# Reordering the one-time setup work (DCA keys and values, affine columns, FFN scales, output bias) across the first two pipeline trips on ScalarE, VectorE and TensorE

A Trainium2 kernel in raw Bass, reviewed for correctness before it was run.

## The reference

~~~python
import numpy as np
import jax
import jax.numpy as jnp
def _softmax(x, axis=-1):
    return jax.nn.softmax(x, axis=axis)
def _gelu(x):
    return jax.nn.gelu(x, approximate=True)
def _silu(x):
    return jax.nn.silu(x)
def _sigmoid(x):
    return jax.nn.sigmoid(x)
def _layernorm(x, axis=-1, eps=1e-05):
    m = jnp.mean(x, axis=axis, keepdims=True)
    v = jnp.var(x, axis=axis, keepdims=True)
    return (x - m) / jnp.sqrt(v + eps)
def _scatter_add(tgt, idx, src, axis=0):
    return tgt.at[idx].add(src)
def _segment_sum(src, seg, n):
    return jax.ops.segment_sum(src, seg, n)
kernel_name = 'mk_xattn_ffn_d1_seqx_r4_77ce2e'
def setup_inputs(seed: int=0):
    np.random.seed(seed)
    _w = jnp.asarray
    def _rec_inputs():
        import jax
        import jax.numpy as jnp
        _rk = jax.random.key(seed)
        x = 7.22e-05 + 1 * jax.random.normal(jax.random.fold_in(_rk, 1), (16, 128, 512), jnp.float32)
        _lenS = 128 - jax.random.randint(jax.random.fold_in(_rk, 7), (16,), 0, max(1, 128 // 4) + 1, jnp.int32)
        _lenS2 = 128 - jax.random.randint(jax.random.fold_in(_rk, 8), (16,), 0, max(1, 128 // 4) + 1, jnp.int32)
        _ctx_1024P = jax.random.normal(jax.random.fold_in(_rk, 11), (16, 16, 256), jnp.float32)
        _ctx_1024c = jax.random.dirichlet(jax.random.fold_in(_rk, 511), 0.3 * jnp.ones((16,), jnp.float32), (16, 128))
        _ctx_1024t = jnp.einsum('bsk,bkd->bsd', _ctx_1024c, _ctx_1024P)
        _ctx_1024t = _ctx_1024t * jax.lax.rsqrt(jnp.mean(jnp.square(_ctx_1024t)) + 1e-12) * 0.953939
        ctx_1024 = -0.000673644 + 1.00013 * (_ctx_1024t + 0.3 * jax.random.normal(jax.random.fold_in(_rk, 611), (16, 128, 256), jnp.float32))
        return (x, ctx_1024)
    x, ctx_1024 = _rec_inputs()
    def _L0_xattn_setup():
        import jax, jax.numpy as jnp
        import numpy as np
        B, S1, S2, DCA = (2, 512, 256, 16)
        QDIM, KDIM, H = (512, 256, 16)
        HD = QDIM // H
        SCALE = HD ** (-0.5)
        EPS = 1e-06
        DCA_WEIGHT = 1.0
        def _ln(t, w, b):
            m = jnp.mean(t, axis=-1, keepdims=True)
            v = jnp.var(t, axis=-1, keepdims=True)
            return (t - m) * jax.lax.rsqrt(v + EPS) * w + b
        def _attn(q, k, v):
            s = jnp.einsum('bhqd,bhkd->bhqk', q, k) * SCALE
            p = jax.nn.softmax(s, axis=-1)
            return jnp.einsum('bhqk,bhkd->bhqd', p, v)
        key = jax.random.key(seed)
        ks = jax.random.split(key, 8)
        w = lambda k, shape: jax.random.normal(k, shape, jnp.float32) * 0.02
        return {'x': jax.random.normal(ks[0], (B, S1, QDIM), jnp.float32), 'y': jax.random.normal(ks[1], (B, S2 + DCA, KDIM), jnp.float32), 'Wq': w(ks[2], (QDIM, QDIM)), 'bq': jnp.zeros((QDIM,), jnp.float32), 'Wk': w(ks[3], (KDIM, QDIM)), 'bk': jnp.zeros((QDIM,), jnp.float32), 'Wv': w(ks[4], (KDIM, QDIM)), 'bv': jnp.zeros((QDIM,), jnp.float32), 'Wkv_dca': w(ks[5], (KDIM, 2 * QDIM)), 'bkv_dca': jnp.zeros((2 * QDIM,), jnp.float32), 'qn_w': jnp.ones((HD,), jnp.float32), 'qn_b': jnp.zeros((HD,), jnp.float32), 'kn_w': jnp.ones((HD,), jnp.float32), 'kn_b': jnp.zeros((HD,), jnp.float32), 'kn_dca_w': jnp.ones((HD,), jnp.float32), 'kn_dca_b': jnp.zeros((HD,), jnp.float32), 'Wo': w(ks[6], (QDIM, QDIM)), 'bo': jnp.zeros((QDIM,), jnp.float32)}
    _L0_xattn_all = _L0_xattn_setup()
    _L0_xattn_in = {k: v for k, v in _L0_xattn_all.items() if k in ('Wq', 'bq', 'Wk', 'bk', 'Wv', 'bv', 'Wkv_dca', 'bkv_dca', 'qn_w', 'qn_b', 'kn_w', 'kn_b', 'kn_dca_w', 'kn_dca_b', 'Wo', 'bo')}
    del _L0_xattn_all
    def _L0_ffn_setup():
        import jax, jax.numpy as jnp
        import numpy as np
        LHS_BITS = 8
        RHS_BITS = 8
        def fake_quant(x, bits, axes):
            qmax = 2.0 ** (bits - 1) - 1.0
            amax = jnp.max(jnp.abs(x), axis=axes, keepdims=True)
            scale = jnp.where(amax > 0, amax / qmax, jnp.ones_like(amax))
            q = jnp.clip(jnp.round(x / scale), -qmax, qmax) * scale
            return x + jax.lax.stop_gradient(q - x)
        key = jax.random.key(seed)
        k1, k2, k3 = jax.random.split(key, 3)
        B, S, D, F = (4, 512, 512, 512)
        x = jax.random.normal(k1, (B, S, D), dtype=jnp.float32)
        kernel = jax.random.normal(k2, (D, F), dtype=jnp.float32) * (1.0 / np.sqrt(D))
        bias = jax.random.normal(k3, (F,), dtype=jnp.float32) * 0.02
        return {'x': x, 'kernel': kernel, 'bias': bias}
    _L0_ffn_all = _L0_ffn_setup()
    _L0_ffn_in = {k: v for k, v in _L0_ffn_all.items() if k in ('kernel', 'bias')}
    del _L0_ffn_all
    return {'x': x, 'ctx_1024': ctx_1024, 'L0_xattn_Wq': _L0_xattn_in['Wq'], 'L0_xattn_bq': _L0_xattn_in['bq'], 'L0_xattn_Wk': _L0_xattn_in['Wk'], 'L0_xattn_bk': _L0_xattn_in['bk'], 'L0_xattn_Wv': _L0_xattn_in['Wv'], 'L0_xattn_bv': _L0_xattn_in['bv'], 'L0_xattn_Wkv_dca': _L0_xattn_in['Wkv_dca'], 'L0_xattn_bkv_dca': _L0_xattn_in['bkv_dca'], 'L0_xattn_qn_w': _L0_xattn_in['qn_w'], 'L0_xattn_qn_b': _L0_xattn_in['qn_b'], 'L0_xattn_kn_w': _L0_xattn_in['kn_w'], 'L0_xattn_kn_b': _L0_xattn_in['kn_b'], 'L0_xattn_kn_dca_w': _L0_xattn_in['kn_dca_w'], 'L0_xattn_kn_dca_b': _L0_xattn_in['kn_dca_b'], 'L0_xattn_Wo': _L0_xattn_in['Wo'], 'L0_xattn_bo': _L0_xattn_in['bo'], 'L0_ffn_kernel': _L0_ffn_in['kernel'], 'L0_ffn_bias': _L0_ffn_in['bias']}
def reference(x, ctx_1024, L0_xattn_Wq, L0_xattn_bq, L0_xattn_Wk, L0_xattn_bk, L0_xattn_Wv, L0_xattn_bv, L0_xattn_Wkv_dca, L0_xattn_bkv_dca, L0_xattn_qn_w, L0_xattn_qn_b, L0_xattn_kn_w, L0_xattn_kn_b, L0_xattn_kn_dca_w, L0_xattn_kn_dca_b, L0_xattn_Wo, L0_xattn_bo, L0_ffn_kernel, L0_ffn_bias):
    import jax
    import jax.numpy as jnp
    def _L0_xattn_ref(x, y, Wq, bq, Wk, bk, Wv, bv, Wkv_dca, bkv_dca, qn_w, qn_b, kn_w, kn_b, kn_dca_w, kn_dca_b, Wo, bo):
        import jax, jax.numpy as jnp
        import numpy as np
        B, S1, S2, DCA = (2, 512, 256, 16)
        QDIM, KDIM, H = (512, 256, 16)
        HD = QDIM // H
        SCALE = HD ** (-0.5)
        EPS = 1e-06
        DCA_WEIGHT = 1.0
        def _ln(t, w, b):
            m = jnp.mean(t, axis=-1, keepdims=True)
            v = jnp.var(t, axis=-1, keepdims=True)
            return (t - m) * jax.lax.rsqrt(v + EPS) * w + b
        def _attn(q, k, v):
            s = jnp.einsum('bhqd,bhkd->bhqk', q, k) * SCALE
            p = jax.nn.softmax(s, axis=-1)
            return jnp.einsum('bhqk,bhkd->bhqd', p, v)
        b, s1, _ = x.shape
        y_dca = y[:, -DCA:, :]
        y_main = y[:, :-DCA, :]
        kv_dca = (y_dca @ Wkv_dca + bkv_dca).reshape(b, DCA, 2, H, HD)
        k_dca = _ln(kv_dca[:, :, 0], kn_dca_w, kn_dca_b)
        v_dca = kv_dca[:, :, 1]
        s2 = y_main.shape[1]
        q = _ln((x @ Wq + bq).reshape(b, s1, H, HD), qn_w, qn_b)
        kv = jnp.concatenate([y_main @ Wk + bk, y_main @ Wv + bv], axis=-1)
        kv = kv.reshape(b, s2, H, 2 * HD)
        k = _ln(kv[..., :HD], kn_w, kn_b)
        v = kv[..., HD:]
        qT = q.transpose(0, 2, 1, 3)
        ctx = _attn(qT, k.transpose(0, 2, 1, 3), v.transpose(0, 2, 1, 3))
        ctx = ctx.transpose(0, 2, 1, 3).reshape(b, s1, QDIM)
        ctx_dca = _attn(qT, k_dca.transpose(0, 2, 1, 3), v_dca.transpose(0, 2, 1, 3))
        ctx_dca = ctx_dca.transpose(0, 2, 1, 3).reshape(b, s1, QDIM)
        ctx = ctx + DCA_WEIGHT * ctx_dca
        return ctx @ Wo + bo
    def _L0_ffn_ref(x, kernel, bias):
        import jax, jax.numpy as jnp
        import numpy as np
        LHS_BITS = 8
        RHS_BITS = 8
        def fake_quant(x, bits, axes):
            qmax = 2.0 ** (bits - 1) - 1.0
            amax = jnp.max(jnp.abs(x), axis=axes, keepdims=True)
            scale = jnp.where(amax > 0, amax / qmax, jnp.ones_like(amax))
            q = jnp.clip(jnp.round(x / scale), -qmax, qmax) * scale
            return x + jax.lax.stop_gradient(q - x)
        bq = fake_quant(bias, RHS_BITS, -1)
        xq = fake_quant(x, LHS_BITS, -1)
        kq = fake_quant(kernel, RHS_BITS, 0)
        y = jnp.einsum('bsd,df->bsf', xq, kq)
        y = y + bq[None, None, :]
        y = jax.nn.relu(y)
        return fake_quant(y, LHS_BITS, -1)
    x = x + _L0_xattn_ref(_layernorm(x, axis=-1), ctx_1024, L0_xattn_Wq, L0_xattn_bq, L0_xattn_Wk, L0_xattn_bk, L0_xattn_Wv, L0_xattn_bv, L0_xattn_Wkv_dca, L0_xattn_bkv_dca, L0_xattn_qn_w, L0_xattn_qn_b, L0_xattn_kn_w, L0_xattn_kn_b, L0_xattn_kn_dca_w, L0_xattn_kn_dca_b, L0_xattn_Wo, L0_xattn_bo)
    x = x + _L0_ffn_ref(_layernorm(x, axis=-1), L0_ffn_kernel, L0_ffn_bias)
    return x
_drawn_inputs = setup_inputs
def setup_inputs(seed=0):
    import zlib
    import numpy as np
    out = dict(_drawn_inputs(seed))
    spreads = {'L0_xattn_bq': (0.0, 0.564),
     'L0_xattn_bk': (0.0, 0.1),
     'L0_xattn_bv': (0.0, 0.1),
     'L0_xattn_bkv_dca': (0.0, 0.1),
     'L0_xattn_qn_w': (1.0, 0.6),
     'L0_xattn_qn_b': (0.0, 0.8),
     'L0_xattn_kn_w': (1.0, 0.6),
     'L0_xattn_kn_b': (0.0, 0.8),
     'L0_xattn_kn_dca_w': (1.0, 0.6),
     'L0_xattn_kn_dca_b': (0.0, 0.8),
     'L0_xattn_bo': (0.0, 0.1)}
    factors = {'L0_ffn_bias': 4.704}
    for name, (base, spread) in spreads.items():
        noise = np.random.default_rng([zlib.crc32(name.encode()), seed]).standard_normal(out[name].shape)
        drawn = base * np.exp(spread * noise) if base else spread * noise
        out[name] = jnp.asarray(drawn.astype(out[name].dtype))
    for name, factor in factors.items():
        out[name] = (out[name] * factor).astype(out[name].dtype)
    return out
~~~

## The kernel before

This version passed the check below.

Parts that the change does not touch are left out, as marked.

~~~python
from contextlib import ExitStack
import numpy as np
import concourse.bass as bass
from concourse import mybir
FP32 = mybir.dt.float32
FP32R = mybir.dt.float32r
FP16 = mybir.dt.float16
BF16 = mybir.dt.bfloat16
I32 = mybir.dt.int32
ALU = mybir.AluOpType
ACT = mybir.ActivationFunctionType
AX = mybir.AxisListType
class Batch:
    def __init__(self, const, reg=None):
        self.const, self.reg = const, reg
        self.parity = const % 2
    def back(self, n):
        return Batch(self.const - n, self.reg)
    def has(self, n):
        return self.reg is not None or self.const >= n
    def first(self):
        return self.reg is None and self.const == 0
# ... lines 23 to 43 left out
def xattn_ffn(nc, x, ctx, Wq, bq, Wk, bk, Wv, bv, Wkv_dca, bkv_dca, qn_w, qn_b, kn_w, kn_b,
              kn_dca_w, kn_dca_b, Wo, bo, ffn_kernel, ffn_bias, out, dca_scratch):
    B, T, D = x.shape
    CD = ctx.shape[2]
    DCA = 16
    MAIN = ctx.shape[1] - DCA
    H = 16
    HD = D // H
    P = 128
    XC, YC = D // P, CD // P
    G = 4
    HG = H // G
    VW = 2 * HD + 2
    SCALE = float(HD) ** -0.5
    LN_EPS, HEAD_EPS = 1e-5, 1e-6
    QMAX = 127.0
    TINY = 1e-30
    ROUND = 1.5 * 2.0 ** 23
    EXPONENT = 0x7F800000
    with ExitStack() as stack:
        def sb(name, shape, dt=FP32):
            return stack.enter_context(nc.sbuf_tensor(name, shape, dt))
        def signal(name, per_batch=1, step=1):
            return Signal(stack.enter_context(nc.semaphore(name)), per_batch, step)
        def parity_signal(name, step=16):
            return ParitySignal([stack.enter_context(nc.semaphore(f"{name}{p}")) for p in range(2)], step)
        bank = [stack.enter_context(nc.psum_tensor(f"bank{i}", [P, 512], FP32)) for i in range(8)]
# ... lines 71 to 248 left out
        def _(sp):
# ... lines 250 to 287 left out
            def step(L, A, N, Bt, C, D):
# ... lines 289 to 299 left out
                if N is not None:
# ... lines 301 to 326 left out
                    def low_keys():
                        sp.wait_ge(*klo_ready.of(N))
                        sp.wait_ge(*dcacols_ready.of(N))
                        spread(k_lo, k_to, (1, 3), kstack_in)
# ... lines 331 to 335 left out
                    elif N.second():
                        sp.wait_ge(bias_made.sem, 2)
                        sp.wait_ge(kvdca_ready.sem, 2)
                    if N.first():
                        high_queries()
# ... lines 341 to 351 left out
                    if N.first():
                        sp.wait_ge(kvdca_ready.sem, 4)
                        residual()
                        sp.wait_ge(kvdca_copied.sem, 4)
                        sp.dma_start(dca_scratch.rearrange("(j p) n -> p j n", p=P), kv_dca[:, :, 1]).then_inc(dca_stored.sem, 16)
                        sp.wait_ge(dca_stored.sem, 16)
                        dca_values()
# ... lines 359 to 364 left out
        def _(pool):
# ... lines 366 to 373 left out
            g.memset(epsilon[:], LN_EPS).then_inc(epsilon_made.sem, 1)
            g.memset(ones3[:], 0.0).then_inc(pool_steps.sem, 1)
            pool.wait_ge(pool_steps.sem, 3)
            g.memset(ones3[0:3, :], 1.0).then_inc(tiles_made.sem, 1)
            g.memset(v_aug[:], 0.0).then_inc(pool_steps.sem, 1)
            g.memset(minus_half[:], -0.5).then_inc(tiles_made.sem, 1)
# ... lines 380 to 384 left out
            pool.wait_ge(pool_steps.sem, 5)
            g.memset(v_aug[0:MAIN, :, :, 2 * HD + 1:VW], 0.0).then_inc(tiles_made.sem, 1)
            g.memset(v_aug[0:MAIN, :, :, 2 * HD:2 * HD + 1], 1.0).then_inc(tiles_made.sem, 1)
            def blocks(t):
                return t.rearrange("p (c n) -> p c n", n=P)
# ... lines 390 to 403 left out
            def step(L, A, N, Bt, C, D):
# ... lines 405 to 425 left out
                def dca_columns(dst, src):
                    cols = slice(DCA * N.index(), DCA * (N.index() + 1))
                    g.tensor_copy(dst[:, :, MAIN:P], src[:, :, cols]).then_inc(dcacols_ready.sem, 1)
                def dca_low(j):
                    pool.wait_ge(dcan_ready.sem, j + 1)
# ... lines 431 to 504 left out
        def _(act):
            s = nc.scalar
            def copy(dst, src):
                return s.activation(dst, src, ACT.Copy)
            def load(into, dst, src):
# ... lines 510 to 518 left out
            s.preload_act_table_set("natural_log_exp_and_others")
            def setup_keys():
                for n in range(2):
                    act.wait_ge(wkv_centred.sem, n + 1)
                    copy(value_half(wk_hi[:], n), key_heads(n)).then_inc(wkhi_ready.sem, 1)
            def setup_transposed():
                act.wait_ge(ydcaT_ready.sem, 1)
                copy(y_dcaT[:].rearrange("p j c n -> p (j c n)"), bank[7][:, :]).then_inc(ydcaT_copied.sem, 1)
            def setup_weights():
                for n in range(2):
                    act.wait_ge(wkv_in.sem, 16 * 2)
                    copy(value_half(wv_hi[:], n), value_heads(n)).then_inc(wvhi_ready.sem, 1)
                setup_transposed()
                for half in range(2):
                    act.wait_ge(wq_centred.sem, half + 1)
                    part = slice(XC // 2 * half, XC // 2 * (half + 1))
                    copy(wq_hi[:, part], wq_raw[:, part]).then_inc(wqhi_ready.sem, 1)
            def setup_selectors():
                act.wait_ge(rows_selected.sem, 1)
                for seg, lo, hi in ((0, 0, MAIN), (1, MAIN, P)):
                    copy(sel[:, :, lo:hi], sel_rows[:].rearrange("p (h s) -> p h s", s=2)[:, :, seg:seg + 1]
                         .to_broadcast([P, H, hi - lo])).then_inc(sel_made.sem, 1)
            def setup_columns():
                act.wait_ge(fk_in.sem, 16)
                for c in range(2):
                    s.activation(prob_store[:, c], fk_raw[:, c], ACT.Abs).then_inc(fkmag_ready.sem, 1)
            def setup_columns_left():
                act.wait_ge(fkpair_ready.sem, 1)
                for c, into in ((2, prob_store[:, 1]), (3, fk_mag)):
                    s.activation(into, fk_raw[:, c], ACT.Abs).then_inc(fkmag_ready.sem, 1)
            def setup_squares():
                for j in range(2):
                    act.wait_ge(kvdca_ready.sem, j + 1)
                    copy(kv_dca[:, j, 0], bank[4 + j][:, :]).then_inc(kvdca_copied.sem, 1)
                act.wait_ge(kvdca_copied.sem, 2)
                s.activation(dca_sq[:], kv_dca[:, :, 0], ACT.Square).then_inc(dcasq_ready.sem, 1)
            def setup_values():
                for j in range(2):
                    act.wait_ge(kvdca_ready.sem, j + 3)
                    copy(kv_dca[:, j, 1], bank[7 - j][:, :]).then_inc(kvdca_copied.sem, 1)
            def setup_heads():
                act.wait_ge(dcass_ready.sem, 1)
                s.activation(dca_small[:, 1], dca_small[:, 0], ACT.Ln).then_inc(dcaln_ready.sem, 1)
                act.wait_ge(dcaln_ready.sem, 1)
                s.activation(dca_small[:, 2], dca_small[:, 1], ACT.Exp, scale=-0.5).then_inc(dcaexp_ready.sem, 1)
            def setup_wo():
                act.wait_ge(wo_in.sem, 16)
                copy(wo_hi[:], wo_raw[:]).then_inc(wohi_ready.sem, 1)
            def setup_dca(j):
                act.wait_ge(affine_ready.sem, 2)
                act.wait_ge(dcaT_ready.sem, j + 1)
# ... lines 570 to 574 left out
            def setup_ffn():
                act.wait_ge(fwide_ready.sem, 1)
                copy(fk_scale[:], bank[0][:, :]).then_inc(fkscale_ready.sem, 1)
                copy(fk_inv[:], bank[1][:, :]).then_inc(fkscale_ready.sem, 1)
            def step(L, A, N, Bt, C, D):
                def rsqrt(ln_at, exp_at, src, sig_in, ln_sig, exp_sig, batch, k):
# ... lines 581 to 601 left out
                def squared_keys():
# ... lines 603 to 606 left out
                    if A.has(1):
                        act.wait_ge(*kss_ready.of(A.back(1)))
                    s.activation(k_sq[0:MAIN], k_raw[0:MAIN, A.parity], ACT.Square).then_inc(ksq_ready.sem, 1)
                def heads(b):
                    rsqrt(qk_small[:, 1], qk_small[:, 2], qk_small[:, 0], head_steps, head_ln, head_exp, b, 1)
                def flat(t):
                    return t.rearrange("p c n -> p (c n)")
                def expo(gr):
# ... lines 615 to 621 left out
                    s.activation(flat(probs[:, gr % 2]), bank[4 + gr % 2][:, :], ACT.Exp,
                                 scale=exp_scale[:, 0:1]).then_inc(probs_ready.sem, 1)
                def normed(T_ready, bk, keys, first_col, n, n_ready, lo_done):
                    if N.first():
                        act.wait_ge(affine_ready.sem, 2)
# ... lines 627 to 633 left out
                def high(hi, n, n_ready, keys, put, done):
                    act.wait_ge(*n_ready.of(N))
                    if N.has(1):
                        act.wait_ge(*put.of(N.back(1)))
                    copy(hi[:, :, 0:keys], n.rearrange("p (c n) -> p c n", n=P)[:, :, 0:keys]).then_inc(done.sem, 1)
                if N is not None:
                    if not N.second():
                        heads(N)
                    if N.first():
                        act.wait_ge(tiles_made.sem, 7)
                    act.wait_ge(*v_ready.of(N))
                    if N.has(2):
                        act.wait_ge(*pv_ready.of(N.back(2)))
                    copy(v_aug[0:MAIN, N.parity, :, 0:HD],
                         bank[3][0:MAIN, :].rearrange("p (h d) -> p h d", d=HD)).then_inc(vaug_ready.sem, 1)
                if A is not None:
                    act.wait_ge(*yT_ready.of(A))
                    if A.has(1):
                        act.wait_ge(*v_ready.of(A.back(1)))
                    copy(flat(yT_hi[:]), bank[1][:, 0:CD]).then_inc(yhi_ready.sem, 1)
                    act.wait_ge(*xT_ready.of(A))
                    if A.has(1):
                        act.wait_ge(*q_ready.of(A.back(1)))
                    copy(flat(xT_hi[:]), bank[0][:, :]).then_inc(xhi_ready.sem, 1)
                    if A.first():
                        setup_keys()
                        setup_weights()
                if N is not None:
                    if N.first():
                        setup_dca(0)
                    normed(kT_ready, 6, MAIN, 2, k_n, kn_ready, klo_ready)
                    normed(qT_ready, 2, P, 0, q_n, qn_ready, qlo_ready)
                    high(k_hi, k_n, kn_ready, MAIN, kstack_in, khi_ready)
                    high(q_hi, q_n, qn_ready, P, qstack_in, qhi_ready)
                if Bt is not None:
                    act.wait_ge(*maxP_ready.of(Bt))
                    if Bt.has(1):
                        act.wait_ge(*shifted_ready.of(Bt.back(1)))
                    copy(maxT[:], bank[1][:, :].bitcast(BF16)[:, 0:P]).then_inc(maxT_ready.sem, 1)
                if N is not None and N.first():
                    setup_columns_left()
                if A is not None:
                    if A.first():
                        for n, made in ((1, bank[1]), (0, bank[7])):
                            act.wait_ge(bias_made.sem, 2 - n)
                            copy(bias_full[:, n], made[:, :]).then_inc(bias_copied.sem, 1)
                        setup_squares()
                        squared_keys()
                        token_statistics()
                        setup_columns()
                        setup_heads()
                if N is not None and N.first():
                    setup_dca(1)
                if L is not None and not L.second():
                    token_statistics()
                if Bt is not None:
                    expo(0)
                    expo(1)
                if A is not None and not A.first():
                    squared_keys()
# ... lines 694 to 702 left out
                if C is not None:
                    act.wait_ge(*fT_ready.of(C))
                    if C.has(1):
                        act.wait_ge(*ffn_ready.of(C.back(1)))
                    copy(flat(f_intT[:]), bank[1][:, :].bitcast(BF16)[:, 0:P * XC]).then_inc(fintT_ready.sem, 1)
                if A is not None:
                    act.wait_ge(*qraw_ready.of(A))
                    if A.has(1):
                        act.wait_ge(*qss_ready.of(A.back(1)))
                    s.activation(q_sq, q_raw[:, A.parity], ACT.Square).then_inc(qsq_ready.sem, 1)
                if N is not None and N.first():
                    heads(A)
                    setup_wo()
                    setup_values()
                    setup_ffn()
                    setup_selectors()
                if D is not None and not final(D):
                    act.wait_ge(*yrnd_ready.of(D))
                    if D.has(1):
                        act.wait_ge(*result_ready.of(D.back(1)))
                    s.activation(f_u, f_yr, ACT.Relu, bias=minus_round[:, 0:1]).then_inc(u_ready.sem, 1)
                if Bt is not None and final(Bt):
                    act.wait_ge(*attn_ready.of(Bt.back(1)))
                    for half in range(2):
                        act.wait_ge(tailT_ready.sem, half + 1)
                        copy(half_chunks(cT_hi, half), half_chunks(tail_bank[half][:, :].rearrange("p (c n) -> p c n", n=P), half)
                             ).then_inc(tailhi_ready.sem, 1)
                if C is not None and not final(C):
# ... lines 731 to 735 left out
                if Bt is not None and not final(Bt):
                    act.wait_ge(*cT_ready.of(Bt))
                    if Bt.has(1):
                        act.wait_ge(*attn_ready.of(Bt.back(1)))
                    copy(flat(cT_hi[:]), bank[6][:, :]).then_inc(chi_ready.sem, 1)
            run(act, step)
        @block.vector
        def _(dve):
# ... lines 744 to 791 left out
            def setup_norms():
# ... lines 793 to 802 left out
                v.tensor_scalar(exp_scale[:], exp_scale[:], SCALE, None, ALU.mult).then_inc(pow2_ready.sem, 1)
            def setup_keys():
                setup_biases()
                dve.wait_ge(wkv_in.sem, 16 * 2)
# ... lines 807 to 810 left out
            def setup_queries():
# ... lines 812 to 814 left out
                centre(wq_raw[:].rearrange("p c (h d) -> p c h d", d=HD), head_mean[:, 3], wq_centred, 2)
            def setup_squares():
                dve.wait_ge(dcasq_ready.sem, 1)
                link(v.tensor_reduce(dca_ss[:], dca_sq[:].rearrange("p j (h d) -> p j h d", d=HD), AX.X, ALU.add))
                v.tensor_scalar(dca_small[:, 0], dca_ss[:], 1.0 / HD, HEAD_EPS, ALU.mult, ALU.add
                                ).then_inc(dcass_ready.sem, 1)
            def setup_affine():
                dve.wait_ge(gcols_ready.sem, 1)
                v.tensor_scalar(affine[:, 0:2], bank[6][:, 0:2], pow2_inv[:, 0:1], None, ALU.mult
# ... lines 824 to 827 left out
                v.tensor_tensor(bv_sum[:], bv_cols[:, 0:XC], bv_cols[:, XC:2 * XC], ALU.add
                                ).then_inc(bv_sum_ready.sem, 1)
            def setup_scales():
                dve.wait_ge(dcaexp_ready.sem, 1)
                link(newton(1, dca_small[:, 0], dca_small[:, 2], dca_small[:, 3]))
                link(newton(2, dca_small[:, 3], dca_small[:, 2], dca_small[:, 4]))
                link(newton(3, dca_small[:, 4], dca_small[:, 2], dca_small[:, 5]))
            def setup_dca(j):
                v.tensor_tensor(head_inner(dca_t[:, j]), by_head(kv_dca[:, j, 0]), wide(dca_small[:, 5, j]), ALU.mult
                                ).then_inc(dcat_ready.sem, 1)
            def setup_pairs():
                dve.wait_ge(fkmag_ready.sem, 2)
                v.tensor_tensor(fk_abs, prob_store[:, 0], prob_store[:, 1], ALU.max).then_inc(fkpair_ready.sem, 1)
            def setup_columns():
                dve.wait_ge(fkmag_ready.sem, 4)
                link(v.tensor_tensor(fk_abs, prob_store[:, 0], prob_store[:, 1], ALU.max))
                v.tensor_tensor(fk_abs, prob_store[:, 0], fk_mag, ALU.max).then_inc(fkabs_ready.sem, 1)
            def setup_maxima():
# ... lines 846 to 848 left out
                v.reciprocal(fk_cols[:, 1], fk_cols[:, 0]).then_inc(fcols_ready.sem, 1)
            def setup_output():
                dve.wait_ge(outb_ready.sem, 1)
                dve.wait_ge(bo_in.sem, 16)
# ... lines 853 to 885 left out
            def step(L, A, N, Bt, C, D):
                def maxima(gr):
# ... lines 888 to 892 left out
                    for seg, lo, hi in ((0, 0, MAIN), (1, MAIN, P)):
                        v.tensor_reduce(neg_max[:, HG * gr:HG * (gr + 1), seg], s4[:, :, lo:hi], AX.X, ALU.max,
                                        negate=True).then_inc(max_ready.sem, 1)
                def normalise(gr):
                    dve.wait_ge(*pv_ready.of(Bt, gr + 1))
# ... lines 898 to 914 left out
                def sum_squares(n, rows, sq, sq_ready, done):
# ... lines 916 to 920 left out
                    v.tensor_reduce(qk_ss[0:rows, n], grouped(sq[0:rows]), AX.X, ALU.add).then_inc(done.sem, 1)
                def biased_keys():
                    dve.wait_ge(*k_ready.of(A))
                    if A.first():
# ... lines 925 to 953 left out
                def head_products(b):
# ... lines 955 to 961 left out
                    if b.has(1):
                        dve.wait_ge(*kT_ready.of(b.back(1)))
                    v.tensor_tensor(head_inner(k_t[0:MAIN]), by_head(k_raw[0:MAIN, b.parity]),
                                    wide(qk_small[0:MAIN, 5, 1]), ALU.mult).then_inc(kt_ready.sem, 1)
                    if b.has(1):
                        dve.wait_ge(*qT_ready.of(b.back(1)))
# ... lines 968 to 975 left out
                if C is not None and final(C):
                    for half in range(2):
                        dve.wait_ge(tailhi_ready.sem, half + 1)
                        v.tensor_tensor(half_chunks(cT_lo, half),
                                        half_chunks(tail_bank[half][:, :].rearrange("p (c n) -> p c n", n=P), half),
                                        half_chunks(cT_hi, half).bitcast(FP32), ALU.subtract
                                        ).then_inc(taillo_ready.sem, 1)
                if N is not None and not N.second():
                    if N.first():
                        setup_scales()
                        setup_dca(0)
                    head_products(N)
                    if N.first():
                        setup_dca(1)
                        setup_pairs()
                if Bt is not None and Bt.first():
                    setup_ffn_bias()
                if A is not None:
                    low_part(yT_lo, yT_hi, bank[1][:, 0:CD], yhi_ready, v_ready, A, ylo_ready)
                    if A.first():
                        setup_queries()
                if Bt is not None and Bt.first():
                    low_part(xT_lo, xT_hi, bank[0][:, :], xhi_ready, q_ready, A, xlo_ready)
                if Bt is not None:
# ... lines 1000 to 1005 left out
                    v.tensor_copy(max_parts[:, 0:2 * H], flat(neg_max[:])).then_inc(maxhi_ready.sem, 1)
                    dve.wait_ge(*maxhi_ready.of(Bt))
                    v.tensor_tensor(max_parts[:, 2 * H:4 * H], flat(neg_max[:]), max_parts[:, 0:2 * H], ALU.subtract
                                    ).then_inc(maxlo_ready.sem, 1)
                if A is not None and not (Bt is not None and Bt.first()):
                    low_part(xT_lo, xT_hi, bank[0][:, :], xhi_ready, q_ready, A, xlo_ready)
                if A is not None:
                    if A.first():
                        low_queries()
                        setup_norms()
                        setup_affine()
                        biased_keys()
                        setup_squares()
                if Bt is not None and Bt.first():
                    low_query()
                    low_output()
                    setup_ffn(0)
                if C is not None:
                    if C.first():
                        dve.wait_ge(fkint_ready.sem, 1)
                    dve.wait_ge(*attn_ready.of(C))
                    dve.wait_ge(*xplus_ready.of(C))
# ... lines 1028 to 1058 left out
                if D is not None:
                    dve.wait_ge(*yscale_steps.of(D, 1))
                    v.tensor_scalar(row_scale(D), f_small[:, 11:12], 1.0 / QMAX, None, ALU.mult
                                    ).then_inc(yscale_steps.sem, 1)
                if D is not None:
                    dve.wait_ge(*yscale_steps.of(D, 2))
                    v.reciprocal(f_small[:, 13:14], row_scale(D)).then_inc(yscale_steps.sem, 1)
                if N is not None:
                    if N.first():
                        biased_keys()
                        setup_output()
                        setup_columns()
                if Bt is not None and final(Bt):
                    normalise(0)
                if C is not None:
                    dve.wait_ge(*fcent_ready.of(C))
                    v.tensor_reduce(f_small[:, 7:8], f_cent, AX.X, ALU.max, apply_absolute_value=True
                                    ).then_inc(ln2_steps.sem, 1)
                    dve.wait_ge(*ln2_steps.of(C, 5))
                    v.tensor_scalar(f_small[:, 9:10], f_small[:, 7:8], TINY, 1.0 / QMAX, ALU.max, ALU.mult
# ... lines 1079 to 1107 left out
                    if final(Bt):
                        finish(D.back(1))
                if A is not None:
                    sum_squares(0, P, q_sq, qsq_ready, qss_ready)
                if N is not None:
                    if N.first():
                        head_means(A)
                        setup_maxima()
                        head_products(A)
                    maxima(0)
                    maxima(1)
                if C is not None and final(C):
                    dve.wait_ge(*ffn_ready.of(C))
                    dve.wait_ge(*ln2_steps.of(C))
                    dve.wait_ge(*yscale_steps.of(C.back(1), 1))
                    v.scalar_tensor_tensor(f_z, bank[0][:, :], f_small[:, 10:11], fk_scale[:], ALU.mult, ALU.mult
                                           ).then_inc(zs_ready.sem, 1)
                if D is not None and final(D):
                    dve.wait_ge(*yscale_steps.of(D))
# ... lines 1127 to 1134 left out
        def _(pe):
            mm, tr = nc.tensor.matmul, nc.tensor.transpose
            def split_product(dst, xT_h, xT_l, w_h, w_l, chunks, m):
                first = chunks[0] == 0
                end = xT_h.shape[1] - 1
                for c in chunks:
                    for a, w in ((xT_h, w_h), (xT_h, w_l), (xT_l, w_h)):
                        last = mm(dst, a[:, c, 0:m], w[:, c, :], start=first,
                                  stop=c == end and a is xT_l)
                        first = False
                return last
            pe.wait_ge(idents_made.sem, 2)
            def setup_transposed():
                pe.wait_ge(dca_in.sem, 16 * 2)
                for j in range(2):
                    for c in range(YC):
                        last = tr(bank[7][:, P * (YC * j + c):P * (YC * j + c + 1)], y_dca[:, j, P * c:P * (c + 1)],
                                  ident[:])
                last.then_inc(ydcaT_ready.sem, 1)
            def setup_keys():
                pe.wait_ge(ydcaT_copied.sem, 1)
                pe.wait_ge(wd_centred.sem, 1)
                for j in range(2):
                    for c in range(YC):
                        mm(bank[4 + j][:, :], y_dcaT[:, j, c, :], wd_raw[:, c, 0, :], start=c == 0, stop=False)
                    mm(bank[4 + j][:, :], ones3[0:3, :], bias_split[:, 2], start=False, stop=True).then_inc(kvdca_ready.sem, 1)
            def setup_values():
                pe.wait_ge(out_bias_ready.sem, 1)
                for j in range(2):
                    if j:
                        pe.wait_ge(*kn_ready.of(Batch(0)))
                    for c in range(YC):
                        last = mm(bank[7 - j][:, :], y_dcaT[:, j, c, :], wd_raw[:, c, 1, :], start=c == 0, stop=c == YC - 1)
                    last.then_inc(kvdca_ready.sem, 1)
            def setup_biases():
                pe.wait_ge(bias_split_ready.sem, 48)
                pe.wait_ge(ydcaT_copied.sem, 1)
                for n, to in ((1, bank[1]), (0, bank[7])):
                    mm(to[:, :], ones3[0:3, :], bias_split[:, n], start=True, stop=True).then_inc(bias_made.sem, 1)
            def setup_columns():
                pe.wait_ge(rows_made.sem, 1)
                for n in range(6):
# ... lines 1177 to 1179 left out
                tr(bank[6][:, 8:16], bv_rows[:], ident[0:8, 0:8]).then_inc(gcols_ready.sem, 1)
            def setup_dca(j):
                pe.wait_ge(dcat_ready.sem, j + 1)
                for c in range(XC):
                    last = tr(bank[4 + j][:, P * c:P * (c + 1)], dca_t[:, j, P * c:P * (c + 1)], ident[:])
                last.then_inc(dcaT_ready.sem, 1)
            def setup_columns_wide():
# ... lines 1187 to 1189 left out
                last.then_inc(fkT_ready.sem, 1)
            def setup_scales():
                pe.wait_ge(fcols_ready.sem, 1)
                for n in range(2):
# ... lines 1194 to 1196 left out
                last.then_inc(fwide_ready.sem, 1)
            def setup_output():
                pe.wait_ge(wo_in.sem, 16)
                pe.wait_ge(bias_copied.sem, 2)
# ... lines 1201 to 1205 left out
            def step(L, A, N, Bt, C, D):
# ... lines 1207 to 1225 left out
                def weigh(gr):
                    pe.wait_ge(*probs_ready.of(Bt, gr + 1))
                    if gr == 0:
# ... lines 1229 to 1231 left out
                        if N is not None:
                            pe.wait_ge(*kn_ready.of(N))
                    if gr == 1 and Bt.first():
                        pe.wait_ge(kvdca_copied.sem, 4)
                    if gr == 1 and Bt.has(1):
                        pe.wait_ge(*x1_ready.of(Bt.back(1)))
                    if gr >= 2:
                        pe.wait_ge(*seg_ready.of(Bt, gr - 1))
                    for h in range(HG):
                        last = mm(bank[6 + gr % 2][:, VW * h:VW * (h + 1)], probs[:, gr % 2, h],
                                  v_aug[:, Bt.parity, HG * gr + h], start=True, stop=True)
                    last.then_inc(pv_ready.sem, 1)
                if Bt is not None:
                    if Bt.first():
                        pe.wait_ge(sel_made.sem, 2)
                if N is not None and N.first():
                    setup_output()
                if A is not None:
                    p = A.parity
                    pe.wait_ge(*y_loaded.of(A))
                    if A.const == 2:
                        pe.wait_ge(fkscale_ready.sem, 2)
                    for c in range(YC):
                        last = tr(bank[1][:, P * c:P * (c + 1)], y_in[:, p, P * c:P * (c + 1)], ident[:])
                    last.then_inc(yT_ready.sem, 1)
                    pe.wait_ge(*xn_ready.of(A))
# ... lines 1258 to 1280 left out
                    else:
                        pe.wait_ge(*chi_ready.of(C))
                        pe.wait_ge(*clo_ready.of(C))
                        split_product(bank[7][:, :], cT_hi, cT_lo, wo_hi, wo_lo, range(XC), P
                                      ).then_inc(attn_ready.sem, 1)
                if N is not None:
                    if N.first():
                        pe.wait_ge(affine_ready.sem, 2)
                        pe.wait_ge(bv_sum_ready.sem, 1)
                        setup_dca(0)
                    pe.wait_ge(*kt_ready.of(N))
                    for c in range(XC):
                        last = tr(bank[6][:, P * c:P * c + MAIN], k_t[0:MAIN, P * c:P * (c + 1)], ident[0:MAIN, 0:MAIN])
                    last.then_inc(kT_ready.sem, 1)
                    pe.wait_ge(*qt_ready.of(N))
                    pe.wait_ge(*qraw_ready.of(N))
                    for c in range(XC):
                        last = tr(bank[2][:, P * c:P * (c + 1)], q_t[:, P * c:P * (c + 1)], ident[:])
                    last.then_inc(qT_ready.sem, 1)
                    if N.first():
                        setup_dca(1)
                def transposed_maxima():
                    pe.wait_ge(*maxhi_ready.of(Bt))
                    pe.wait_ge(*maxlo_ready.of(Bt))
                    if A is not None:
                        pe.wait_ge(*yhi_ready.of(A))
                        pe.wait_ge(*ylo_ready.of(A))
                    tr(bank[1][:, :].bitcast(BF16)[:, 0:P], max_parts[:], identb[:]).then_inc(maxP_ready.sem, 1)
                if A is not None:
                    if A.first():
                        pe.wait_ge(wklo_ready.sem, 2)
                        pe.wait_ge(tiles_made.sem, 5)
                    pe.wait_ge(*yhi_ready.of(A))
                    pe.wait_ge(*ylo_ready.of(A))
                    if N is not None:
                        pe.wait_ge(*vaug_ready.of(N))
                    split_product(bank[3][0:MAIN, :], yT_hi, yT_lo, wk_hi, wk_lo, range(YC), MAIN).then_inc(k_ready.sem, 1)
                    if A.first():
                        setup_biases()
                        setup_keys()
                        setup_columns()
                if Bt is not None and not Bt.first():
                    transposed_maxima()
                if A is not None:
                    if A.first():
                        pe.wait_ge(wqlo_ready.sem, 1)
                    pe.wait_ge(*xhi_ready.of(A))
                    pe.wait_ge(*xlo_ready.of(A))
                    if N is not None:
                        pe.wait_ge(*qn_ready.of(N))
# ... lines 1331 to 1336 left out
                if Bt is not None and Bt.first():
                    transposed_maxima()
                if Bt is not None and not Bt.first():
                    first_shifted()
                if A is not None:
                    if A.first():
                        pe.wait_ge(wqlo_ready.sem, 2)
                    split_product(bank[2][:, :], xT_hi, xT_lo, wq_hi, wq_lo, range(XC // 2, XC), P
                                  ).then_inc(q_ready.sem, 1)
                if N is not None and N.first():
                    setup_columns_wide()
                    setup_values()
                    setup_scales()
                if Bt is not None and Bt.first():
                    first_shifted()
                if Bt is not None:
                    weigh(0)
                    shifted(2)
                    weigh(1)
                    shifted(3)
                if Bt is not None:
# ... lines 1358 to 1385 left out
                if C is not None:
                    if C.first():
                        pe.wait_ge(fkint_ready.sem, 2)
                    pe.wait_ge(*fintT_ready.of(C))
                    for c in range(XC):
                        last = mm(bank[0][:, :], f_intT[:, c, :], fk_int[:, c, :], start=c == 0, stop=c == XC - 1)
                    last.then_inc(ffn_ready.sem, 1)
                if N is not None and A is not None:
                    early_scores()
                if Bt is not None and final(Bt):
                    tail_context(1)
                if Bt is not None and not final(Bt):
                    pe.wait_ge(*ctx_ready.of(Bt))
                    pe.wait_ge(*seg_ready.of(Bt))
                    for c in range(XC):
                        last = tr(bank[6][:, P * c:P * (c + 1)],
                                  ctx_out[:, HG * c:HG * (c + 1)].rearrange("p h d -> p (h d)"), ident[:])
                    last.then_inc(cT_ready.sem, 1)
                if A is not None:
# ... lines 1405 to 1410 left out
_INS = ["x", "ctx_1024", "L0_xattn_Wq", "L0_xattn_bq", "L0_xattn_Wk", "L0_xattn_bk", "L0_xattn_Wv", "L0_xattn_bv",
        "L0_xattn_Wkv_dca", "L0_xattn_bkv_dca", "L0_xattn_qn_w", "L0_xattn_qn_b", "L0_xattn_kn_w", "L0_xattn_kn_b",
        "L0_xattn_kn_dca_w", "L0_xattn_kn_dca_b", "L0_xattn_Wo", "L0_xattn_bo", "L0_ffn_kernel", "L0_ffn_bias"]
def kernel(**inputs):
# ... lines 1415 to 1418 left out
    for name in _INS:
        a = np.ascontiguousarray(inputs[name])
        arrays[f"in_{name}"] = a
        args.append(nc.dram_tensor(f"in_{name}", a.shape, mybir.dt.from_np(a.dtype), kind="ExternalInput").ap())
    shape = tuple(arrays["in_x"].shape)
    out = nc.dram_tensor("out_0", shape, FP32, kind="ExternalOutput").ap()
    scratch = nc.dram_tensor("dca_scratch", (256, shape[2]), FP32, kind="Internal").ap()
# ... lines 1426 to 1429 left out
~~~

## The change

The change spreads the one-time preparation more evenly over the first two trips, so that the first batch's projections do not queue behind work that is needed only later. The DCA key product is split into `setup_keys(0)` and `setup_keys(1)` around the query product. The DCA squares, norms and transposes move behind the first batch's own heads in the second trip. The output bias and the DCA value product go later in the second trip, the value product to its end, after the first scores, because only the weighing in trip three needs the DCA values.

~~~diff
--- before.py
+++ after.py
@@ -545,12 +545,13 @@
             def setup_columns_left():
                 act.wait_ge(fkpair_ready.sem, 1)
                 for c, into in ((2, prob_store[:, 1]), (3, fk_mag)):
                     s.activation(into, fk_raw[:, c], ACT.Abs).then_inc(fkmag_ready.sem, 1)
+            def setup_copied(j):
+                act.wait_ge(kvdca_ready.sem, j + 1)
+                copy(kv_dca[:, j, 0], bank[4 + j][:, :]).then_inc(kvdca_copied.sem, 1)
             def setup_squares():
-                for j in range(2):
-                    act.wait_ge(kvdca_ready.sem, j + 1)
-                    copy(kv_dca[:, j, 0], bank[4 + j][:, :]).then_inc(kvdca_copied.sem, 1)
+                setup_copied(1)
                 act.wait_ge(kvdca_copied.sem, 2)
                 s.activation(dca_sq[:], kv_dca[:, :, 0], ACT.Square).then_inc(dcasq_ready.sem, 1)
             def setup_values():
                 for j in range(2):
@@ -639,8 +640,9 @@
                 if N is not None:
                     if not N.second():
                         heads(N)
                     if N.first():
+                        setup_squares()
                         act.wait_ge(tiles_made.sem, 7)
                     act.wait_ge(*v_ready.of(N))
                     if N.has(2):
                         act.wait_ge(*pv_ready.of(N.back(2)))
@@ -658,14 +660,17 @@
                     if A.first():
                         setup_keys()
                         setup_weights()
                 if N is not None:
+                    normed(kT_ready, 6, MAIN, 2, k_n, kn_ready, klo_ready)
                     if N.first():
-                        setup_dca(0)
-                    normed(kT_ready, 6, MAIN, 2, k_n, kn_ready, klo_ready)
+                        setup_heads()
                     normed(qT_ready, 2, P, 0, q_n, qn_ready, qlo_ready)
                     high(k_hi, k_n, kn_ready, MAIN, kstack_in, khi_ready)
                     high(q_hi, q_n, qn_ready, P, qstack_in, qhi_ready)
+                    if N.first():
+                        setup_dca(0)
+                        setup_columns()
                 if Bt is not None:
                     act.wait_ge(*maxP_ready.of(Bt))
                     if Bt.has(1):
                         act.wait_ge(*shifted_ready.of(Bt.back(1)))
@@ -676,13 +681,11 @@
                     if A.first():
                         for n, made in ((1, bank[1]), (0, bank[7])):
                             act.wait_ge(bias_made.sem, 2 - n)
                             copy(bias_full[:, n], made[:, :]).then_inc(bias_copied.sem, 1)
-                        setup_squares()
+                        setup_copied(0)
                         squared_keys()
                         token_statistics()
-                        setup_columns()
-                        setup_heads()
                 if N is not None and N.first():
                     setup_dca(1)
                 if L is not None and not L.second():
                     token_statistics()
@@ -712,11 +715,11 @@
                     s.activation(q_sq, q_raw[:, A.parity], ACT.Square).then_inc(qsq_ready.sem, 1)
                 if N is not None and N.first():
                     heads(A)
                     setup_wo()
-                    setup_values()
                     setup_ffn()
                     setup_selectors()
+                    setup_values()
                 if D is not None and not final(D):
                     act.wait_ge(*yrnd_ready.of(D))
                     if D.has(1):
                         act.wait_ge(*result_ready.of(D.back(1)))
@@ -981,14 +984,12 @@
                                         half_chunks(cT_hi, half).bitcast(FP32), ALU.subtract
                                         ).then_inc(taillo_ready.sem, 1)
                 if N is not None and not N.second():
                     if N.first():
-                        setup_scales()
-                        setup_dca(0)
+                        setup_affine()
                     head_products(N)
                     if N.first():
-                        setup_dca(1)
-                        setup_pairs()
+                        setup_squares()
                 if Bt is not None and Bt.first():
                     setup_ffn_bias()
                 if A is not None:
                     low_part(yT_lo, yT_hi, bank[1][:, 0:CD], yhi_ready, v_ready, A, ylo_ready)
@@ -1011,12 +1012,13 @@
                     low_part(xT_lo, xT_hi, bank[0][:, :], xhi_ready, q_ready, A, xlo_ready)
                 if A is not None:
                     if A.first():
                         low_queries()
+                        biased_keys()
                         setup_norms()
-                        setup_affine()
-                        biased_keys()
-                        setup_squares()
+                    elif N.first():
+                        setup_scales()
+                        setup_dca(0)
                 if Bt is not None and Bt.first():
                     low_query()
                     low_output()
                     setup_ffn(0)
@@ -1064,10 +1066,11 @@
                     dve.wait_ge(*yscale_steps.of(D, 2))
                     v.reciprocal(f_small[:, 13:14], row_scale(D)).then_inc(yscale_steps.sem, 1)
                 if N is not None:
                     if N.first():
+                        setup_dca(1)
+                        setup_pairs()
                         biased_keys()
-                        setup_output()
                         setup_columns()
                 if Bt is not None and final(Bt):
                     normalise(0)
                 if C is not None:
@@ -1113,8 +1116,9 @@
                     if N.first():
                         head_means(A)
                         setup_maxima()
                         head_products(A)
+                        setup_output()
                     maxima(0)
                     maxima(1)
                 if C is not None and final(C):
                     dve.wait_ge(*ffn_ready.of(C))
@@ -1150,15 +1154,14 @@
                     for c in range(YC):
                         last = tr(bank[7][:, P * (YC * j + c):P * (YC * j + c + 1)], y_dca[:, j, P * c:P * (c + 1)],
                                   ident[:])
                 last.then_inc(ydcaT_ready.sem, 1)
-            def setup_keys():
+            def setup_keys(j):
                 pe.wait_ge(ydcaT_copied.sem, 1)
                 pe.wait_ge(wd_centred.sem, 1)
-                for j in range(2):
-                    for c in range(YC):
-                        mm(bank[4 + j][:, :], y_dcaT[:, j, c, :], wd_raw[:, c, 0, :], start=c == 0, stop=False)
-                    mm(bank[4 + j][:, :], ones3[0:3, :], bias_split[:, 2], start=False, stop=True).then_inc(kvdca_ready.sem, 1)
+                for c in range(YC):
+                    mm(bank[4 + j][:, :], y_dcaT[:, j, c, :], wd_raw[:, c, 0, :], start=c == 0, stop=False)
+                mm(bank[4 + j][:, :], ones3[0:3, :], bias_split[:, 2], start=False, stop=True).then_inc(kvdca_ready.sem, 1)
             def setup_values():
                 pe.wait_ge(out_bias_ready.sem, 1)
                 for j in range(2):
                     if j:
@@ -1243,10 +1246,8 @@
                     last.then_inc(pv_ready.sem, 1)
                 if Bt is not None:
                     if Bt.first():
                         pe.wait_ge(sel_made.sem, 2)
-                if N is not None and N.first():
-                    setup_output()
                 if A is not None:
                     p = A.parity
                     pe.wait_ge(*y_loaded.of(A))
                     if A.const == 2:
@@ -1286,9 +1287,8 @@
                 if N is not None:
                     if N.first():
                         pe.wait_ge(affine_ready.sem, 2)
                         pe.wait_ge(bv_sum_ready.sem, 1)
-                        setup_dca(0)
                     pe.wait_ge(*kt_ready.of(N))
                     for c in range(XC):
                         last = tr(bank[6][:, P * c:P * c + MAIN], k_t[0:MAIN, P * c:P * (c + 1)], ident[0:MAIN, 0:MAIN])
                     last.then_inc(kT_ready.sem, 1)
@@ -1296,10 +1296,8 @@
                     pe.wait_ge(*qraw_ready.of(N))
                     for c in range(XC):
                         last = tr(bank[2][:, P * c:P * (c + 1)], q_t[:, P * c:P * (c + 1)], ident[:])
                     last.then_inc(qT_ready.sem, 1)
-                    if N.first():
-                        setup_dca(1)
                 def transposed_maxima():
                     pe.wait_ge(*maxhi_ready.of(Bt))
                     pe.wait_ge(*maxlo_ready.of(Bt))
                     if A is not None:
@@ -1316,10 +1314,11 @@
                         pe.wait_ge(*vaug_ready.of(N))
                     split_product(bank[3][0:MAIN, :], yT_hi, yT_lo, wk_hi, wk_lo, range(YC), MAIN).then_inc(k_ready.sem, 1)
                     if A.first():
                         setup_biases()
-                        setup_keys()
-                        setup_columns()
+                        setup_keys(0)
+                    elif N.first():
+                        setup_dca(0)
                 if Bt is not None and not Bt.first():
                     transposed_maxima()
                 if A is not None:
                     if A.first():
@@ -1342,11 +1341,15 @@
                     if A.first():
                         pe.wait_ge(wqlo_ready.sem, 2)
                     split_product(bank[2][:, :], xT_hi, xT_lo, wq_hi, wq_lo, range(XC // 2, XC), P
                                   ).then_inc(q_ready.sem, 1)
+                    if A.first():
+                        setup_keys(1)
+                        setup_columns()
                 if N is not None and N.first():
+                    setup_dca(1)
                     setup_columns_wide()
-                    setup_values()
+                    setup_output()
                     setup_scales()
                 if Bt is not None and Bt.first():
                     first_shifted()
                 if Bt is not None:
@@ -1391,8 +1394,10 @@
                         last = mm(bank[0][:, :], f_intT[:, c, :], fk_int[:, c, :], start=c == 0, stop=c == XC - 1)
                     last.then_inc(ffn_ready.sem, 1)
                 if N is not None and A is not None:
                     early_scores()
+                    if N.first():
+                        setup_values()
                 if Bt is not None and final(Bt):
                     tail_context(1)
                 if Bt is not None and not final(Bt):
                     pe.wait_ge(*ctx_ready.of(Bt))
~~~

## The check

The check is the build for the chip, then a run in the instruction-level simulator with its race detector on. The run must end, and the outputs must be finite and agree with the reference within bounds. The ways it can end:

A. it passes
B. a data race: two accesses to the same memory (SBUF, PSUM or DRAM) that nothing orders, a PSUM bank conflict among them
C. a semaphore race: a wait that different increments can meet, or an increment or clear that is not ordered with a wait and can change what the wait sees
D. deadlock or hang: instructions wait on each other for ever, whether the build finds the cycle, the simulator stops, or the run times out
E. NaN or inf turns up in an output or on the way
F. wrong values: finite, but they differ from the reference by more than the check allows
G. a read of memory that was never written or still holds another tile's data, or an access out of bounds
H. the build refuses the kernel: no space, an operand or instruction that the hardware rules do not allow, or a check of the builder such as low-precision accumulation
I. the chip stops the program with an error

## The review, before the run

Trips: trip 1 has A=0; trip 2 has N=0, A=1; trip 3 has Bt=0, N=1, A=2.

**Deadlock, trip 2.** The DCA chain runs as follows:
- ACT `setup_squares` needs `kvdca_ready` 2, which PE gives in trip 1.
- DVE `setup_squares` follows, then ACT `setup_heads`, after the kT `normed`.
- DVE `setup_scales` and `setup_dca(0)` follow, then PE `setup_dca(0)`, then ACT `setup_dca(0)` and `setup_columns`.
- DVE `setup_pairs`, ACT `setup_columns_left` and DVE `setup_columns` follow for the FFN part.

kT needs `affine_ready` and `kt_ready`, both given earlier by DVE. PE `setup_values` needs `out_bias_ready`. That comes from DVE `setup_output`, which needs PE `setup_output`, and PE issues that earlier. SP waits for `kvdca_ready` 4 only in its last visible N block. No cycle found.

**Counts.** `kvdca_ready` still reaches 4, all from PE. `kvdca_copied` reaches 4, all from ACT, in the order 1, 2, 3, 4. `fkmag_ready`, `dcat_ready` and `dcaT_ready` keep their totals. `elif N.first()` is safe because N exists whenever A is past the first batch.

**Bank 1.** PE `setup_output` used to wait for `bias_copied` 2 before yT(1) overwrote bank 1, and that wait has moved later. The v product reuses bank 3 after k, so it should wait for DVE's biased keys. Those read `bias_full[:, 1]`, the first of the two bias copies. This is probably still ordered, through hidden lines.

**Banks 4 and 5.** `setup_dca(j)` overwrites the keys only after `dcat_ready`, which follows both ACT copies. The early scores come after `setup_scales`, whose `fcols_ready` follows `sum_squares` on q_sq(1). ACT makes that after `setup_dca(1)`. Ordered.

**Bank 6, columns.** kT(0) still waits for `affine_ready` 2 and `bv_sum_ready`. Safe.

**Bank 7.** `setup_values` j=0 waits for `out_bias_ready`. In trip 3, `weigh(1)` waits for `kvdca_copied.sem, 4`. Safe.

**Bank 6, values: the place that deserves the least trust.** `setup_values` on PE writes `bank[7 - j]`, so j=1 lands in bank 6. ACT reads it with `copy(kv_dca[:, j, 1], bank[7 - j][:, :])`. The next PE write to bank 6 is kT(1) in trip 3: `tr(bank[6][:, P * c:P * c + MAIN], ...)`.

Before the change, ACT ran `setup_values`, `setup_ffn`, `setup_selectors`. PE's trip-3 waits `sel_made` 2 and, at `A.const == 2`, `fkscale_ready` 2 both followed the value copies. They protected bank 6 without naming it. Now ACT runs `setup_ffn`, `setup_selectors`, `setup_values`, so both semaphores can be full while the copies are still pending.

The other waits on the path do not help:
- `kt_ready` of batch 1 comes from `head_products(A)` on DVE, which now precedes `setup_output`. It is therefore given before PE even begins `setup_values`.
- `y_loaded(2)` and `xn_ready(2)` belong to batch 2's load and normalisation and have no visible link to the copy.
- PE waits for `kvdca_copied` 4 only in `weigh(1)`, well after kT(1).

A PE write and an ACT read of all quadrants of one bank are therefore unordered. The Trainium skill's "PSUM — Partial Sum Buffer" page says such an overlap is not arbitrated and raises a collision error. Even if the v product, yT(2) and xT(2) usually give ACT time to finish, a race detector looks for an ordering, not for luck. A hidden wait between `xn_ready` and the N block could close this, but the later guard in `weigh(1)` suggests there is none.

**SBUF.** `prob_store` is now filled in trip 2. Its last reader precedes `fwide_ready`, which ACT waits for before trip 3's `expo`. `wd_raw` and `y_dcaT` live longer, but SP's `residual()` waits for `kvdca_ready` 4. Aliases behind `fk_mag` cannot be seen, but its order of use is unchanged.

**Numerics, shapes, build.** The formulas and operands are the same; only their order differs.

Chances: A 17%, B 71%, C 2%, D 6%, E 1%, F 1%, G 1%, H 0.5%, I 0.5%.

Forecast: B.

## The result

The version failed with a data race.

~~~text
PsumBankConflict: PSUM bank conflict (core 0): PE WRITE(bank6) and the earlier Activation READ(bank6) both use PSUM bank 6, partitions 0-31, and nothing orders them: the earlier instruction is Activation instruction #61 and engine PE is only synchronized with Activation instructions through #59. Two engines may not access one 2048-byte PSUM bank within the same 32-partition quadrant at the same time, reads included and whether or not their bytes overlap (here partitions 0-127 on Activation and 0-127 on PE): the bank is one single-ported RAM per partition and the hardware does not arbitrate. On trn2 the NEFF runs to completion and NRT reports TRAINIUM_NC_ERROR_TYPE_PSUM_COLLISION (NRT_EXEC_COMPLETED_WITH_ERR, code 1004), a colliding read can return corrupted data and a colliding Activation or DVE write is mostly dropped; measured for every pairing of a PE write, an Activation read or write and a DVE read or write in one block, clean across quadrants and across banks. Order the two with a semaphore wait, or put them on different banks. (neuron-cc's scheduler fences such pairs, in a pass concourse does not run; Tile serializes the accesses to each PSUM bank.)
Prior Instruction I-1248 : ACT Activation wait:S[kvdca_ready]>=4 out=[dt.float32@kv_dca_set+1536:[[2048, 128], [1, 512]]] in=[dt.float32@bank6_set:[[512, 128], [1, 512]], 0, 1, 0] func=ActivationFunctionType.Copy  update:S[kvdca_copied]++1
Current Instruction I-4432 :  PE Matmult wait:S[kt_ready]>=2 out=[dt.float32@bank6_set:[[512, 128], [1, 112]]] in=[dt.float32@ident_set:[[128, 112], [1, 112]], dt.float32@wq_raw_set+512:[[2048, 112], [1, 128]]] start_tensor_calc=True stop_tensor_calc=True is_transpose=True tile_size=(128, 128) tile_position=(0, 0) 
~~~

## The repair

A later version passed the same check. Against the failing version:

~~~diff
--- before.py
+++ after.py
@@ -1282,18 +1282,20 @@
                     else:
                         pe.wait_ge(*chi_ready.of(C))
                         pe.wait_ge(*clo_ready.of(C))
                         split_product(bank[7][:, :], cT_hi, cT_lo, wo_hi, wo_lo, range(XC), P
                                       ).then_inc(attn_ready.sem, 1)
                 if N is not None:
                     if N.first():
                         pe.wait_ge(affine_ready.sem, 2)
                         pe.wait_ge(bv_sum_ready.sem, 1)
+                    if N.second():
+                        pe.wait_ge(kvdca_copied.sem, 4)
                     pe.wait_ge(*kt_ready.of(N))
                     for c in range(XC):
                         last = tr(bank[6][:, P * c:P * c + MAIN], k_t[0:MAIN, P * c:P * (c + 1)], ident[0:MAIN, 0:MAIN])
                     last.then_inc(kT_ready.sem, 1)
                     pe.wait_ge(*qt_ready.of(N))
                     pe.wait_ge(*qraw_ready.of(N))
                     for c in range(XC):
                         last = tr(bank[2][:, P * c:P * (c + 1)], q_t[:, P * c:P * (c + 1)], ident[:])
                     last.then_inc(qT_ready.sem, 1)
~~~

## Why

**The two instructions.** The tool names an ACT read of bank 6 and a PE write of bank 6. The ACT instruction waits for `kvdca_ready` 4 and writes `kv_dca`. It is therefore the j=1 turn of `setup_values`, where `bank[7 - j]` is bank 6: `copy(kv_dca[:, j, 1], bank[7 - j][:, :])`.

The PE instruction waits for `kt_ready` 2 and writes 112 columns, which is `MAIN`. With one increment per batch, the value 2 belongs to batch 1. This is the transpose `tr(bank[6][:, P * c:P * c + MAIN], ...)` in the trip with Bt=0, N=1, A=2.

**What ordered them before.** At the end of the trip with N=0, ACT ran `setup_wo`, `setup_values`, `setup_ffn`, `setup_selectors`. In the next trip PE waits first for `sel_made` 2, then, at `A.const == 2`, for `fkscale_ready` 2. Both increments came later than the value copies in ACT's order. A wait for either one also covered the read of bank 6, although neither mentions it.

**What the change did.** It moved ACT's `setup_values()` behind `setup_selectors()`. Both semaphores can now be full while the value copies are pending. By code order, the j=0 copy comes immediately before the j=1 copy, and the second `sel` copy immediately before that. If ACT's numbers are consecutive, #61 is the j=1 copy and #59 is the second `sel` copy. That matches "only synchronized with Activation instructions through #59".

**Why no other wait helps.**
- `kt_ready` 2 comes from `head_products(A)` on DVE in the trip before. DVE issues it ahead of `setup_output`, which appears, in lines left out, to give `out_bias_ready`, which PE's `setup_values` needs. The increment is therefore given before the value product exists.
- `kvdca_copied` 4 is the right signal, but the only PE wait for it in the printed code is in `weigh(1)`, which comes after kT(1) in PE's order.
- `vaug_ready` of batch 1 and `yhi_ready` of batch 2 are also waited for after the kT transposes.

On the PE side, `setup_values` moved behind `early_scores()`. That puts it late in the trip, with batch 2's y transposes as the printed PE work before kT(1); some lines on the way are left out. It can narrow the time, but the lost ordering comes from the move on ACT.

**The repair.** It is two lines, ahead of the wait for `kt_ready`:

`if N.second():` and `pe.wait_ge(kvdca_copied.sem, 4)`.

The visible increments of `kvdca_copied` are four, all by ACT copies in order: keys 0, keys 1, values 0, values 1. The value 4 is attached to the copy that the tool named. PE therefore starts kT(1) only when that read has completed.

This cures the fault and does not merely silence the check. It cannot close a cycle through the value product, because PE issued that product in the previous trip. The repaired version ran to the end and passed.

The old wait in `weigh(1)` remains. PE has already met it by then, so it now adds nothing. The repair reverts none of the other moves: the split `setup_keys(j)`, the DCA squares, norms and transposes, `setup_affine`, `setup_pairs` and `setup_output` all stay as they were and passed the same check. They are not the cause.

**Not settled.** No run shows whether putting ACT's `setup_values` back in front of `setup_ffn`, and nothing else, would also pass (not run). It also is not shown how often the two accesses would really meet in time.

## On a chip

Yes, it can do harm: the Trainium skill's "PSUM — Partial Sum Buffer" page says the hardware does not arbitrate a PE write against a ScalarE read in one bank and quadrant, ends the run with status 1004, and can hand the reader wrong data. The code adds a second harm: if kT(1) lands before the copy has read bank 6, DCA values of the j=1 half are overwritten by key transposes before they reach `kv_dca`. Whether the two meet on a given run depends on timing, which nothing shown measures.

## The review in hindsight

The forecast was right, and it named the same bank as the tool, and the two lines and the trip that the tool's instructions trace back to. The deciding step was to compare ACT's order before and after: "Before the change, ACT ran `setup_values`, `setup_ffn`, `setup_selectors`." From that it followed that `sel_made` and `fkscale_ready` "protected bank 6 without naming it" and had stopped doing so. It then went through the remaining visible waits on PE's path one by one, including where `kt_ready` 2 is given and where `kvdca_copied` 4 is first waited for.

One real omission is that the review describes the harm only as a collision. The transposes also overwrite data that ACT has yet to read, so the fault is a write-after-read hazard even if the two accesses never fall in the same cycle.

The bank 1 paragraph ended in "probably still ordered, through hidden lines". The repaired version passed without touching that area, so no fault surfaced there.

## What to carry to other kernels

When a step moves later on one engine, list every semaphore that the engine raises after the step's old place and before its new one, and ask which other engines relied on those to know the step was done. A wait on an unrelated signal can be the only guard of a PSUM bank. Then find the next access by another engine, read or write, to each bank the moved step touches, and look for a wait that covers the moved step's completion ahead of that access; the same wait further down the program does not count.
